# A change to a kernel

A Trainium2 kernel in raw Bass. Each change is traced through the code before it is run; then its result is given, and at the end why.

## The inputs

From the reference program:

~~~python
kernel_name = 'mk_adaln_d1_jaxref_r8_09df8c'
~~~

The reference program's inputs, by name, type and shape:

~~~text
L0_attn_x: float32 [32, 256, 128]
L0_attn_wq: float32 [128, 128]
L0_attn_wk: float32 [128, 128]
L0_attn_wv: float32 [128, 128]
L0_attn_wgq: float32 [128, 64]
L0_attn_wgk: float32 [128, 64]
L0_attn_wgv: float32 [128, 64]
L0_attn_r_out_w: float32 [64, 128]
L0_attn_gate_local_w: float32 [16, 8]
L0_attn_gate_remote_w: float32 [16, 8]
L0_attn_w_out: float32 [128, 128]
L0_ffn_gate_w1: float32 [128, 128]
L0_ffn_gate_b1: float32 [128]
L0_ffn_gate_w2: float32 [8, 128]
L0_ffn_gate_b2: float32 [8]
L0_ffn_W1: float32 [512, 128]
L0_ffn_b1: float32 [512]
L0_ffn_W2: float32 [128, 512]
L0_ffn_b2: float32 [128]
L0_ffn_TW1: float32 [8, 512, 128]
L0_ffn_Tb1: float32 [8, 512]
L0_ffn_TW2: float32 [8, 128, 512]
L0_ffn_Tb2: float32 [8, 128]
L0_c: float32 [32, 128]
L0_wmod: float32 [128, 768]
~~~

## The kernel

This version passes the check below. Parts that the changes do not touch are left out, as marked.

~~~python
from contextlib import ExitStack
import numpy as np
import concourse.bass as bass
from concourse import mybir
F32 = mybir.dt.float32
BF16 = mybir.dt.bfloat16
ALU = mybir.AluOpType
ACT = mybir.ActivationFunctionType
AX = mybir.AxisListType
P = 128
D = 128
H, HD = 16, 8
LH = 8
W = 32
NL = 64
E = 8
HALF = 2 * W
BIG = 1e30
def adaln_block(nc, ins, out):
    x_d = ins["L0_attn_x"]
    B, S, _ = x_d.shape
    F = ins["L0_ffn_W1"].shape[0]
    T = S // P
    NB = S // W
    BT = P // W
    POOL = S // NL
    G = H // 4
# ... lines 28 to 34 left out
    N_VBD = 16 * 4
    with ExitStack() as ctx:
        def sb(name, shape, dt=F32):
            return ctx.enter_context(nc.sbuf_tensor(name, shape, dt))
        def sem(name):
            return ctx.enter_context(nc.semaphore(name))
        SB = [ctx.enter_context(nc.psum_tensor(f"SB{k}", [P, 512], F32)) for k in range(4)]
        WB = [ctx.enter_context(nc.psum_tensor(f"WB{k}", [P, 512], F32)) for k in range(4)]
# ... lines 43 to 46 left out
        r_out = sb("r_out", [P, T, D])
        w_out_half = sb("w_out_half", [P, D])
        Pr = sb("Pr", [P, 4, 512])
# ... lines 50 to 53 left out
        PT = sb("PT", [P, G * 2 * S + 2 * P])
# ... lines 55 to 61 left out
        gate_w1T, gate_w2T = sb("gate_w1T", [P, D]), sb("gate_w2T", [P, E])
        gate_b1, gate_b2 = sb("gate_b1", [P, 1]), sb("gate_b2", [E, 1])
# ... lines 64 to 68 left out
        ident = sb("ident", [P, P])
# ... lines 70 to 81 left out
        saT, ca1T, sbT, cb1T, gbT = (sb(n, [P, B]) for n in ("saT", "ca1T", "sbT", "cb1T", "gbT"))
        GA = sb("GA", [P, B * D])
        x_all = sb("x_all", [P, B * S])
        h2T = sb("h2T", [P, B * S])
        hsum = sb("hsum", [P, B])
        st_a, st_d = sb("st_a", [P, T, 6]), sb("st_d", [P, T, 6])
        mv_a, mv_d = sb("mv_a", [P, T, 2]), sb("mv_d", [P, T, 2])
        ve_a, ve_d = sb("ve_a", [P, T]), sb("ve_d", [P, T])
        rstd_a, rstd_d = sb("rstd_a", [P, T]), sb("rstd_d", [P, T])
        minus_one, neg_d, shift_d = sb("minus_one", [P, T]), sb("neg_d", [P, T]), sb("shift_d", [P, T])
        xn_a, xn_d = sb("xn_a", [P, T, D]), sb("xn_d", [P, T, D])
        hT, hpT = sb("hT", [P, S]), sb("hpT", [P, NL])
# ... lines 94 to 99 left out
        GQT, GKT = sb("GQT", [P, S]), sb("GKT", [NL, NL])
        GKBD = sb("GKBD", [P, LH, NL])
        V_rows = sb("V_rows", [P, T, D])
# ... lines 103 to 105 left out
        PlA, PlB = sb("PlA", [P, 1, LH * W]), sb("PlB", [P, 2, LH * W])
        PL = sb("PL", [P, LG, S + P])
        tg = sb("tg", [P, 2, S])
        rden, a_loc, a_gated = sb("rden", [P, S]), sb("a_loc", [P, S]), sb("a_gated", [P, S])
        rlden, rem_n = sb("rlden", [P, P]), sb("rem_n", [P, P])
# ... lines 111 to 121 left out
        (mod_loaded, attn_loaded, w_loaded, tw_loaded, x_loaded, mask_ready, zeros_ready, head_ready, silu_exp,
         silu_ready, siluT_done, siluT_ready, mod_done, mod_ready, ga_ready, ga_stored, ga_loaded,
         attn_w_ready, masks_ready, wT_done, wT_ready) = (sem(n) for n in (
# ... lines 125 to 128 left out
        (stat_a, aggr_a, eps_a, rstd_a_s, xn_a_s, xT_done, hT_ready, hp_ready, qk_done, qt_ready, km_ready,
         k_ready, neg_ready, shift_ready, pts_ready, gqk_done, gq_ready, gkbd_ready) = (sem(n) for n in (
             "stat_a", "aggr_a", "eps_a", "rstd_a_s", "xn_a_s", "xT_done", "hT_ready", "hp_ready", "qk_done",
             "qt_ready", "km_ready", "k_ready", "neg_ready", "shift_ready", "pts_ready", "gqk_done", "gq_ready", "gkbd_ready"))
        (s_ready, mx_ready, s_sub, p_ready, gv_done, gvbd_ready, v_done, vrows_ready, v_stored, vbd_loaded,
         ls_ready, lmx_ready,
         ls_sub, pl_ready, gates_done, tg_ready) = (sem(n) for n in (
# ... lines 136 to 138 left out
        (pt_done, pt_copied, lpt_done, lpt_copied, pv_done, rden_ready, a_ready, ag_ready, lpv_done, rlden_ready,
         remn_ready, rem_done, remg_ready, att_ready, y_done, yga_ready, x1_ready) = (sem(n) for n in (
# ... lines 141 to 143 left out
        (stat_d, aggr_d, eps_d, rstd_d_s, xn_d_s, x2T_done, h2T_ready, hid_done, hid_summed) = (
            sem(n) for n in ("stat_d", "aggr_d", "eps_d", "rstd_d_s", "xn_d_s", "x2T_done", "h2T_ready",
# ... lines 146 to 154 left out
        def at_least(eng, s, value):
            if not isinstance(value, int) or value > 0:
                eng.wait_ge(s, value)
        def bank_free(eng, it, *users):
            for lag, s, per, n in users:
                b = it - lag
                if isinstance(it, int) and not 0 <= b < B:
                    continue
                at_least(eng, s, per * b + n)
                return
        def pipeline(eng, step, after=None):
# ... lines 166 to 175 left out
        def has(it, lag):
            return not isinstance(it, int) or 0 <= it - lag < B
# ... lines 178 to 202 left out
        def _(sp):
            def load_x(b):
                sp.dma_start(x_all[:, bass.ds(b * S, S)].rearrange("p (t d) -> p t d", t=T),
                             x_d[bass.ds(b, 1)].rearrange("b (t p) d -> p (b t) d", p=P)).then_inc(x_loaded, 16)
            def load(weights, loaded):
                for dst, src in weights:
                    sp.dma_start(dst[:] if not isinstance(dst, bass.AP) else dst, src).then_inc(loaded, 16)
# ... lines 210 to 212 left out
            def step(it):
# ... lines 214 to 217 left out
                if has(it, 1):
                    sp.wait_ge(vrows_ready, it)
                    sp.dma_start(v_dram.rearrange("(t p) h n -> p t (h n)", p=P), V_rows[:]).then_inc(v_stored, 16)
                    sp.wait_ge(v_stored, 16 * it)
                    sp.wait_ge(pv_done, it)
                    for h in range(4):
                        sp.dma_start(VBD[W * h:W * h + W, :, h, :], v_dram[:, h, :].rearrange("(k c) n -> c k n", c=W)
                                     ).then_inc(vbd_loaded, 16)
# ... lines 226 to 234 left out
            with sp.Fori(0, NG) as g:
                for j in range(GB):
                    sp.wait_ge(o_ready, g * GB + (j + 1))
                    sp.dma_start(out[bass.ds(g * GB + j, 1)].rearrange("b (t p) d -> p (b t) d", p=P),
                                 o_sb[j % 2][:].rearrange("p (t d) -> p t d", t=T)).then_inc(stored[j % 2], 16)
# ... lines 240 to 242 left out
        def _(pool):
            nc.gpsimd.memset(ident[:], 0.0).then_inc(mask_ready, 1)
            pool.wait_ge(mask_ready, 1)
            nc.gpsimd.affine_select(out=ident[:], in_=ident[:], compare_op=ALU.not_equal, fill=1.0, base=0,
# ... lines 247 to 250 left out
            nc.gpsimd.memset(r_out[:], 0.0).then_inc(zeros_ready, 1)
# ... lines 252 to 261 left out
            def inv_std(b, aggr, mv, ve, eps, rstd, rstd_s):
                pool.wait_ge(aggr, T * (b + 1))
                nc.gpsimd.tensor_tensor(ve[:], mv[:, :, 1], eps_row[:], ALU.add).then_inc(eps, 1)
                pool.wait_ge(eps, b + 1)
                nc.gpsimd.tensor_tensor(rstd[:], ve[:], minus_half[:], ALU.pow).then_inc(rstd_s, 1)
            def step(it):
                if has(it, 1):
                    b = it - 1
                    pool.wait_ge(k_ready, b + 1)
                    nc.gpsimd.tensor_tensor(KM[:, :, W:KW], bc(K_ch[:], [P, 4, S], 1), bc(bd_scale[:], [P, 4, S], 2), ALU.mult
                                            ).then_inc(km_ready, 1)
# ... lines 273 to 280 stand in the diff
                    pool.wait_ge(aggr_d, T * (b + 1))
                    nc.gpsimd.tensor_tensor(ve_d[:], mv_d[:, :, 1], eps_row[:], ALU.add).then_inc(eps_d, 1)
                    nc.gpsimd.tensor_tensor(neg_d[:], mv_d[:, :, 0], minus_one[:], ALU.mult).then_inc(neg_ready, 1)
                    pool.wait_ge(eps_d, b + 1)
                    nc.gpsimd.tensor_tensor(rstd_d[:], ve_d[:], minus_half[:], ALU.pow).then_inc(rstd_d_s, 1)
# ... lines 286 to 291 stand in the diff
                    for i in range(2):
                        pool.wait_ge(pt_copied, 4 * b + 2 * (i + 1))
                        pair = slice(2 * i, 2 * i + 2)
                        nc.gpsimd.tensor_tensor(PT_sum[:, pair, :], both[:, pair, 0, :], both[:, pair, 1, :], ALU.add
                                                ).then_inc(pts_ready, 1)
                if has(it, 3):
                    b = it - 3
                    pool.wait_ge(yga_ready, b + 1)
                    xb = x_all[:, bass.ds(b * S, S)]
                    nc.gpsimd.tensor_tensor(xb, xb, y_ga[:], ALU.add).then_inc(x1_ready, 1)
                if has(it, 2):
                    b = it - 2
                    pool.wait_ge(ag_ready, b + 1)
                    pool.wait_ge(remg_ready, b + 1)
                    at_least(pool, y_done, b)
                    nc.gpsimd.tensor_tensor(attT[:], a_gated[:], rem_g[:], ALU.add).then_inc(att_ready, 1)
            def after(it):
                if it == 0:
                    pool.wait_ge(head_ready, 1)
                if it == 1:
                    pool.wait_ge(ga_ready, 1)
                    pool.dma_start(ga_dram, ga_row).then_inc(ga_stored, 16)
                    pool.wait_ge(ga_stored, 16)
                    pool.dma_start(GA[:], bc(ga_dram.rearrange("b d -> (b d)"), [P, B * D], 0)).then_inc(ga_loaded, 16)
# ... lines 316 to 318 left out
            pipeline(pool, step, after)
        @block.scalar
        def _(act):
            act.wait_ge(mod_loaded, N_MOD)
            nc.scalar.activation(silu_a[:], c_rows[:], ACT.Exp, scale=-1.0).then_inc(silu_exp, 1)
            act.wait_ge(siluT_done, 1)
            nc.scalar.copy(siluT[:], WB[1][:, 0:B]).then_inc(siluT_ready, 1)
# ... lines 326 to 331 stand in the diff
                    act.wait_ge(qk_done, b + 1)
                    at_least(act, km_ready, b)
# ... lines 334 to 367 stand in the diff
                    at_least(act, x2T_done, b)
# ... lines 369 to 398 stand in the diff
                    nc.scalar.copy(W1T[:], WB[3][:]).then_inc(wT_ready, 1)
                    act.wait_ge(wT_done, 2)
                    nc.scalar.copy(W2T[:].rearrange("p c h -> p (c h)"), WB[3][:]).then_inc(wT_ready, 1)
                    act.wait_ge(wT_done, 3)
                    nc.scalar.copy(gate_w1T[:], WB[3][:, 0:P]).then_inc(wT_ready, 1)
                    nc.scalar.copy(gate_w2T[:], WB[3][:, P:P + E]).then_inc(wT_ready, 1)
            pipeline(act, step, after)
            with act.Fori(0, NG) as g:
                for j in range(GB):
# ... lines 408 to 410 left out
                    for c in range(FC):
                        nc.scalar.activation(u[j % 2][:, c, :], WB[2 * (j % 2) + c // 2][:, (c % 2) * S:(c % 2 + 1) * S],
                                             ACT.Gelu_apprx_tanh, bias=mb1T[:, c, bass.ds(g * GB + j, 1)]
                                             ).then_inc(gelu_done, 1)
        @block.vector
        def _(dve):
            n = [0]
            chain = sem("setup_chain")
# ... lines 419 to 425 left out
            then(nc.vector.tensor_scalar(silu_b[:], silu_a[:], 1.0, None, ALU.add))
            then(nc.vector.reciprocal(silu_c[:], silu_b[:]))
            nc.vector.tensor_tensor(silu_b[:], silu_c[:], c_rows[:], ALU.mult).then_inc(silu_ready, 1)
# ... lines 429 to 434 left out
            def modulation():
                dve.wait_ge(mod_done, 1)
                for dst, k, add in ((saT, 0, 0.0), (ca1T, 1, 1.0), (sbT, 2, 0.0), (cb1T, 3, 1.0)):
                    nc.vector.tensor_scalar(dst[:], WB[0][:, k * B:(k + 1) * B], add, None, ALU.add).then_inc(mod_ready, 1)
            def stats(src, st, stat, mv, aggr, b):
                for t in range(T):
                    nc.vector.bn_stats(st[:, t, :], src[:, t * D:(t + 1) * D]).then_inc(stat, 1)
                dve.wait_ge(stat, T * (b + 1))
                nc.vector.memset(wait_carrier[:], 0.0)
                for t in range(T):
                    nc.vector.bn_aggr(mv[:, t, :], st[:, t, :]).then_inc(aggr, 1)
            def normed(src, mv, rstd, xn, xn_s):
                for t in range(T):
                    nc.vector.tensor_scalar(xn[:, t, :], src[:, t * D:(t + 1) * D], mv[:, t, 0:1], rstd[:, t:t + 1],
                                            ALU.subtract, ALU.mult).then_inc(xn_s, 1)
            def maximum(b, k):
                dve.wait_ge(s_ready, 4 * b + (k + 1))
                nc.vector.tensor_reduce(mx[:, k, :], SB[k][:].rearrange("p (h j) -> p h j", h=8), AX.X, ALU.max
                                        ).then_inc(mx_ready, 1)
            def lowered(b, k):
                dve.wait_ge(mx_ready, 4 * b + (k + 1))
                at_least(dve, pt_done, 4 * b + (k - 3))
                nc.vector.tensor_tensor(Pr[:, k, :].rearrange("p (w h c) -> p h w c", w=2, h=8),
                                        SB[k][:].rearrange("p (h w c) -> p h w c", w=2, h=8),
                                        bc(mx[:, k, :], [P, 8, 2, W], 2, 2), ALU.subtract).then_inc(s_sub, 1)
            latent_tiles = ((0, PlA, W), (1, PlB, NL))
            def latent_maximum(b, t, m):
                dve.wait_ge(ls_ready, 2 * b + (t + 1))
                nc.vector.tensor_reduce(lmx[:, t, :], WB[1 - t][:, 0:LH * m].rearrange("p (h j) -> p h j", h=LH),
                                        AX.X, ALU.max).then_inc(lmx_ready, 1)
            def latent_lowered(b, t, pl, m):
                dve.wait_ge(lmx_ready, 2 * b + (t + 1))
                at_least(dve, lpt_done, 2 * b)
                nc.vector.tensor_tensor(pl[:].rearrange("p k (h n) -> p h k n", n=W),
                                        WB[1 - t][:, 0:LH * m].rearrange("p (h k n) -> p h k n", h=LH, n=W),
                                        bc(lmx[:, t, :], [P, LH, m // W, W], 2, 2), ALU.subtract).then_inc(ls_sub, 1)
            def output_times_ga(b):
                dve.wait_ge(y_done, b + 1)
                if isinstance(b, int) and b == 0:
                    dve.wait_ge(ga_loaded, 16)
                at_least(dve, x1_ready, b)
                nc.vector.tensor_tensor(y_ga[:].rearrange("p (t d) -> p t d", t=T),
                                        WB[3][:, 0:S].rearrange("p (t d) -> p t d", t=T),
                                        bc(GA[:, bass.ds(b * D, D)], [P, T, D], 1), ALU.mult).then_inc(yga_ready, 1)
            def step(it):
# ... lines 480 to 504 stand in the diff
                    at_least(dve, lpv_done, b)
                    nc.vector.tensor_tensor(GVBD[:].rearrange("p k g (h d) -> p (k g) h d", h=4),
# ... lines 507 to 546 stand in the diff
                if m < 8:
                    dst = mW1[:, :, m * 64:(m + 1) * 64].rearrange("p b r -> p r b")
                    base = W1T[:, m * 64:(m + 1) * 64]
                else:
                    c, half = divmod(m - 8, 2)
                    dst = mW2[:, c, :, half * 64:half * 64 + 64].rearrange("p b r -> p r b")
                    base = W2T[:, c, half * 64:half * 64 + 64]
                nc.vector.tensor_tensor(dst, psum, bc(base, [P, 64, GB], 2), ALU.add).then_inc(mixed, 1)
            def experts(g0, g1, done):
# ... lines 556 to 558 left out
                nc.vector.tensor_scalar(gT[:, cols], WB[1][0:E, 0:n_b] if g0 == 0 else SB[0][0:E, 0:n_b], 1.0 / S,
                                        gate_b2[:], ALU.mult, ALU.add).then_inc(g_ready, 1)
                dve.wait_ge(g_done, done + 2)
                rows, biases = (WB[1], SB[3]) if g0 == 0 else (SB[1], SB[2])
                for g in range(g0, g1):
                    nc.vector.tensor_tensor(Gd[:, g * J * GB:(g + 1) * J * GB].rearrange("p (j b) -> p j b", j=J),
                                            bc(rows[:, (g - g0) * GB:(g - g0 + 1) * GB], [P, J, GB], 1),
                                            bc(jmask[:], [P, J, GB], 2), ALU.mult).then_inc(g_ready, 1)
                dve.wait_ge(g_done, done + 3)
                for c in range(FC):
                    nc.vector.tensor_scalar(mb1T[:, c, cols], biases[:, c * n_b:(c + 1) * n_b], b1_col[:, c:c + 1], None,
                                            ALU.add).then_inc(g_ready, 1)
                then(nc.vector.tensor_scalar(mb2T[:, cols], biases[:, FC * n_b:(FC + 1) * n_b], b2_col[:], None, ALU.add))
                nc.vector.tensor_tensor(gmb2T[:, cols], mb2T[:, cols], gbT[:, cols], ALU.mult).then_inc(g_ready, 1)
            def after(it):
# ... lines 574 to 579 left out
                if it == 0:
# ... lines 581 to 587 left out
                    nc.vector.tensor_scalar(w_out_half[:], w_out[:], 0.5, None, ALU.mult).then_inc(attn_w_ready, 1)
# ... lines 589 to 610 left out
                    nc.vector.memset(wait_carrier[:], 0.0).then_inc(masks_ready, 1)
            pipeline(dve, step, after)
            def out_row(g, j):
# ... lines 614 to 616 left out
                nc.vector.tensor_tensor(o_sb[j % 2][:], SB[2 + j % 2][:, 0:S], x_all[:, bass.ds((g * GB + j) * S, S)],
                                        ALU.add).then_inc(o_ready, 1)
            def group(g, last):
                for m in range(8, 16):
                    mixed_rows(g, m)
                for j in range(GB):
# ... lines 623 to 625 left out
                    nc.vector.tensor_scalar(fT[j % 2][:], SB[j % 2][:, 0:S], gbT[:, bass.ds(g * GB + j, 1)],
                                            gmb2T[:, bass.ds(g * GB + j, 1)], ALU.mult, ALU.add).then_inc(fT_ready, 1)
# ... lines 628 to 640 left out
        def _(pe):
            mm = nc.tensor.matmul
            pe.wait_ge(mask_ready, 2)
            pe.wait_ge(silu_ready, 1)
            nc.tensor.transpose(WB[1][:, 0:B], silu_b[:], ident[0:B, 0:B]).then_inc(siluT_done, 1)
# ... lines 646 to 649 left out
            mm(WB[2][0:B, 0:D], siluT[:], wmod[:, 2 * D:3 * D], start=True, stop=True).then_inc(mod_done, 1)
# ... lines 651 to 660 left out
            def ffn1(g, j):
# ... lines 662 to 665 left out
                for c in range(FC):
                    if j == 0:
                        pe.wait_ge(mixed, g * 16 + max(2 * (c + 1), 5 + c // 2))
                    last = mm(WB[2 * (j % 2) + c // 2][:, (c % 2) * S:(c % 2 + 1) * S], mW1[:, j, c * P:(c + 1) * P],
                              h2T[:, bass.ds((g * GB + j) * S, S)], start=True, stop=True)
                last.then_inc(ffn1_done, 1)
            def ffn2(g, j):
# ... lines 673 to 675 left out
                for c in range(FC):
                    if j == 0:
                        pe.wait_ge(mixed, g * 16 + 8 + max(2 * (c + 1), 5))
                    last = mm(SB[j % 2][:, 0:S], mW2[:, c, j, :], u[j % 2][:, c, :], start=(c == 0), stop=(c == FC - 1))
                last.then_inc(ffn2_done, 1)
            def final_T(g, j):
                pe.wait_ge(fT_ready, g * GB + (j + 1))
                if j >= 2:
                    pe.wait_ge(o_ready, g * GB + (j - 1))
                for t in range(T):
                    last = nc.tensor.transpose(SB[2 + j % 2][:, t * P:(t + 1) * P], fT[j % 2][:, t * P:(t + 1) * P], ident[:])
                last.then_inc(fin_done, 1)
            def projections(it):
                b = it - 1
                pe.wait_ge(hT_ready, b + 1)
                bank_free(pe, it, (2, ls_sub, 2, 2))
# ... lines 692 to 698 stand in the diff
                if isinstance(it, int) and it == 1:
                    pe.wait_ge(attn_w_ready, 1)
                if isinstance(it, int) and it == 2:
                    pe.wait_ge(wT_ready, 4)
                for t in range(T):
                    last = mm(WB[3][:, t * D:(t + 1) * D], hT[:, t * P:(t + 1) * P], wv[:], start=True, stop=True)
                last.then_inc(v_done, 1)
            def scores(it):
# ... lines 707 to 718 stand in the diff
                       bc(win_bf[rows, 0:HALF], [W, 8, HALF], 1), start=True, stop=False, skip_group_check=True)
                for g in range(G):
                    rows = slice(W * g, W * g + W)
                    mm(SB[g][0:W, 0:4 * HALF].rearrange("p (h j) -> p h j", h=4)[:, :, 0:W], row_sel[rows, 0:W],
                       bc(win_bf[rows, HALF:HALF + W], [W, 4, W], 1), start=False, stop=False, skip_group_check=True)
                for t in range(T):
                    for q in range(BT):
                        blk = BT * t + q
                        for g in range(G):
                            rows = slice(W * g, W * g + W)
                            last = mm(SB[g][W * q:W * q + W, 4 * HALF * t:4 * HALF * (t + 1)].rearrange("p (h j) -> p h j", h=4),
                                      QT[rows, W * blk:W * blk + W], KM[rows, :, W * blk:W * blk + HALF],
# ... lines 731 to 745 stand in the diff
                bank_free(pe, it, (1, qt_ready, 1, 1))
                for g in range(LG):
                    nc.tensor.transpose(WB[0][:, g * P:(g + 1) * P], PlA[:, 0, g * P:(g + 1) * P], ident[:])
                for g in range(LG):
                    last = nc.tensor.transpose(WB[0][:, (2 + g) * P:(3 + g) * P], PlB[:, 0, g * P:(g + 1) * P], ident[:])
                last.then_inc(lpt_done, 1)
                bank_free(pe, it, (1, gq_ready, 2, 2))
                for g in range(LG):
                    last = nc.tensor.transpose(WB[1][:, g * P:(g + 1) * P], PlB[:, 1, g * P:(g + 1) * P], ident[:])
                last.then_inc(lpt_done, 1)
            def values(it):
                b = it - 2
                pe.wait_ge(pt_copied, 4 * (b + 1))
                pe.wait_ge(vbd_loaded, N_VBD * (b + 1))
                pe.wait_ge(tg_ready, b + 1)
                for kb in range(NB):
                    for g in range(G):
                        o = g * 2 * S + kb * W
                        if kb < NB - 1:
                            pt = PT[:, o:o + 2 * (S + W)].rearrange("p (k s) -> p k s", k=2)[:, :, 0:W]
                            dst = WB[2][W * g:W * g + W, kb * W:kb * W + HALF].rearrange("p (k s) -> p k s", k=2)
                        else:
                            pt, dst = PT[:, o:o + W], WB[2][W * g:W * g + W, kb * W:kb * W + W]
                        mm(dst, VBD[:, kb].rearrange("p h (d g) -> p g (h d)", g=G)[:, g, :], pt, start=(kb == 0),
                           stop=(kb == NB - 1), skip_group_check=True)
                pe.wait_ge(pts_ready, T * (b + 1))
                for g in range(G):
                    last = mm(WB[2][W * g:W * g + W, S:2 * S], ones_bd[:], PT_sum[:, g, :], start=False, stop=True,
                              skip_group_check=True)
                last.then_inc(pv_done, 1)
            def latent_values(it):
                b = it - 2
                pe.wait_ge(lpt_copied, 2 * (b + 1))
                pe.wait_ge(gvbd_ready, b + 1)
                for den in range(2):
                    for k in range(2):
                        for t in range(k, T):
                            for g in range(LG):
                                q = (LG * t + g) * W
                                last = mm(WB[0][q:q + W, den * P:(den + 1) * P], ones_bd[:] if den else GVBD[:, k, g, :],
                                          PL[:, g, (t + k) * P:(t + k + 1) * P], start=(den == 0 and k == 0),
                                          stop=(k == t), skip_group_check=True)
                last.then_inc(lpv_done, 1)
            def gates(it):
                bank_free(pe, it, (2, a_ready, 1, 1))
                if isinstance(it, int) and it == 1:
                    pe.wait_ge(ga_ready, 1)
                for k in range(2):
# ... lines 794 to 826 stand in the diff
                    bank_free(pe, it, (1, vrows_ready, 1, 1))
                    for t in range(T):
                        last = mm(WB[3][:, t * P:(t + 1) * P], attT[:, t * P:(t + 1) * P], w_out_half[:], start=True,
# ... lines 830 to 868 stand in the diff
                pe.wait_ge(hid_summed, g1 * GB)
                bank = WB[1] if g0 == 0 else SB[0]
                mm(bank[0:E, 0:n_b], gate_w2T[:], hsum[:, cols], start=True, stop=True).then_inc(g_done, 1)
                if g1 == NG:
                    ffn1(0, 0)
                pe.wait_ge(g_ready, ready + 1)
                rows, biases = (WB[1], SB[3]) if g0 == 0 else (SB[1], SB[2])
                mm(rows[:, 0:n_b], e_rows[:].rearrange("e k j -> e (k j)"), gT[:, cols], start=True, stop=True
                   ).then_inc(g_done, 1)
                for c in range(FC):
                    mm(biases[:, c * n_b:(c + 1) * n_b], tb1[:, c * P:(c + 1) * P], gT[:, cols], start=True, stop=True)
                mm(biases[:, FC * n_b:(FC + 1) * n_b], tb2[:], gT[:, cols], start=True, stop=True).then_inc(g_done, 1)
            def after(it):
                if it == B + 1:
                    experts(0, 1, 0)
                if it == B + 2:
                    pe.wait_ge(tw_loaded, N_TW)
                    pe.wait_ge(g_ready, N_G0)
                    pe.wait_ge(yga_ready, B)
# ... lines 888 to 898 left out
                if it == 1:
                    pe.wait_ge(w_loaded, N_W)
                    pe.wait_ge(vrows_ready, 1)
# ... lines 902 to 910 left out
                    nc.tensor.transpose(WB[3][:, P:P + E], gate_w2, ident[0:E, 0:E]).then_inc(wT_done, 1)
# ... lines 912 to 958 left out
~~~

## The check

Each version is built for the chip and then run in the instruction-level simulator with its race detector on. The run must end, and the outputs must be finite and agree with the reference within bounds. A version can fail by a data race, a semaphore race, a deadlock, NaN or inf, wrong values, a read of memory that it has not written, or a refusal by the build. The simulator fills memory that was never written with NaN and refuses most reads of bytes that still belong to an earlier tile.

## Change 1, to the kernel above

~~~diff
--- before.py
+++ after.py
@@ -273,8 +273,6 @@
                     pool.wait_ge(gq_ready, 2 * (b + 1))
                     nc.gpsimd.tensor_tensor(GKBD[0:NL], bc(GKT[:], [NL, LH, NL], 1),
                                             bc(head[0:NL, 0:LH], [NL, LH, NL], 2), ALU.mult).then_inc(gkbd_ready, 1)
-                if has(it, 0):
-                    inv_std(it, aggr_a, mv_a, ve_a, eps_a, rstd_a, rstd_a_s)
                 if has(it, 4):
                     b = it - 4
                     at_least(pool, xn_d_s, T * b)
@@ -286,6 +284,8 @@
                     pool.wait_ge(rstd_d_s, b + 1)
                     pool.wait_ge(neg_ready, b + 1)
                     nc.gpsimd.tensor_tensor(shift_d[:], neg_d[:], rstd_d[:], ALU.mult).then_inc(shift_ready, 1)
+                if has(it, 0):
+                    inv_std(it, aggr_a, mv_a, ve_a, eps_a, rstd_a, rstd_a_s)
                 if has(it, 2):
                     b = it - 2
                     both = PT[:, 0:G * 2 * S].rearrange("p (g k s) -> p g k s", g=G, k=2)
@@ -326,6 +326,12 @@
             def probs(b, k):
                 act.wait_ge(s_sub, 4 * b + (k + 1))
                 nc.scalar.activation(Pr[:, k, :], Pr[:, k, :], ACT.Exp).then_inc(p_ready, 1)
+            def probs_copy(b, q):
+                act.wait_ge(pt_done, 4 * b + (q + 1))
+                nc.scalar.copy(PT[:, q * 2 * S:(q + 1) * 2 * S], SB[q][:]).then_inc(pt_copied, 1)
+            def latent_exp(b, t, pl):
+                act.wait_ge(ls_sub, 2 * b + (t + 1))
+                nc.scalar.activation(pl[:], pl[:], ACT.Exp).then_inc(pl_ready, 1)
             def step(it):
                 if has(it, 1):
                     b = it - 1
@@ -334,34 +340,32 @@
                     nc.scalar.copy(K_ch[:], WB[0][:, S:2 * S]).then_inc(k_ready, 1)
                     at_least(act, gates_done, b)
                     nc.scalar.copy(QT[:], WB[0][:, 0:S]).then_inc(qt_ready, 1)
-                if has(it, 2):
-                    probs(it - 2, 1)
-                if has(it, 1):
                     act.wait_ge(gqk_done, b + 1)
                     nc.scalar.activation(GQT[0:NL], WB[1][0:NL, 0:S], ACT.Copy, scale=SCALE / POOL).then_inc(gq_ready, 1)
+                    at_least(act, gkbd_ready, b)
                     nc.scalar.copy(GKT[:], WB[1][0:NL, S:S + NL]).then_inc(gq_ready, 1)
                 if has(it, 2):
-                    probs(it - 2, 2)
-                if has(it, 1):
-                    b = it - 1
-                    act.wait_ge(v_done, b + 1)
-                    at_least(act, vbd_loaded, N_VBD * b)
-                    nc.scalar.copy(V_rows[:].rearrange("p t n -> p (t n)"), WB[3][:, 0:T * D]).then_inc(vrows_ready, 1)
-                if has(it, 2):
-                    probs(it - 2, 3)
-                if has(it, 2):
                     b = it - 2
-                    if isinstance(it, int) and it == 2:
-                        act.wait_ge(ga_stored, 16)
+                    probs(b, 1)
                     act.wait_ge(lpt_done, 2 * b + 1)
                     nc.scalar.copy(PL[:, :, 0:S].rearrange("p g (t s) -> p t g s", t=T),
                                    WB[0][:].rearrange("p (t g s) -> p t g s", t=T, g=LG)).then_inc(lpt_copied, 1)
                     act.wait_ge(lpt_done, 2 * b + 2)
                     nc.scalar.copy(PL[:, :, S:S + P],
                                    WB[1][:, 0:2 * P].rearrange("p (g s) -> p g s", g=LG)).then_inc(lpt_copied, 1)
-                    for q in range(4):
-                        act.wait_ge(pt_done, 4 * b + (q + 1))
-                        nc.scalar.copy(PT[:, q * 2 * S:(q + 1) * 2 * S], SB[q][:]).then_inc(pt_copied, 1)
+                    if isinstance(it, int) and it == 2:
+                        act.wait_ge(ga_stored, 16)
+                    probs_copy(b, 0)
+                    probs(b, 2)
+                    probs(b, 3)
+                    probs_copy(b, 1)
+                if has(it, 1):
+                    b = it - 1
+                    act.wait_ge(v_done, b + 1)
+                    at_least(act, vbd_loaded, N_VBD * b)
+                    nc.scalar.copy(V_rows[:].rearrange("p t n -> p (t n)"), WB[3][:, 0:T * D]).then_inc(vrows_ready, 1)
+                if has(it, 2):
+                    probs_copy(it - 2, 2)
                 if has(it, 4):
                     b = it - 4
                     act.wait_ge(shift_ready, b + 1)
@@ -369,30 +373,37 @@
                     for t in range(T):
                         nc.scalar.activation(xn_d[:, t, :], x_all[:, bass.ds(b * S + t * D, D)], ACT.Identity,
                                              scale=rstd_d[:, t:t + 1], bias=shift_d[:, t:t + 1]).then_inc(xn_d_s, 1)
-                    act.wait_ge(x2T_done, b + 1)
-                    nc.scalar.activation(h2T[:, bass.ds(b * S, S)], SB[0][:, 0:S], ACT.Identity,
-                                         scale=cb1T[:, bass.ds(b, 1)], bias=sbT[:, bass.ds(b, 1)]).then_inc(h2T_ready, 1)
-                    act.wait_ge(hid_done, b + 1)
-                    nc.scalar.activation(SB[1][:, 0:S], SB[1][:, 0:S], ACT.Relu, bias=gate_b1[:],
-                                         accum_out=hsum[:, bass.ds(b, 1)]).then_inc(hid_summed, 1)
+                if has(it, 2):
+                    probs_copy(it - 2, 3)
                 if has(it, 0):
                     act.wait_ge(xT_done, it + 1)
                     at_least(act, hp_ready, it)
                     if isinstance(it, int) and it == 0:
                         act.wait_ge(mod_ready, 4)
-                    nc.scalar.activation(hT[:], SB[0][:, 0:S], ACT.Identity, scale=ca1T[:, bass.ds(it, 1)],
+                    nc.scalar.activation(hT[:], SB[1][:, 0:S], ACT.Identity, scale=ca1T[:, bass.ds(it, 1)],
                                          bias=saT[:, bass.ds(it, 1)]).then_inc(hT_ready, 1)
                 if has(it, 1):
+                    latent_exp(it - 1, 0, PlA)
+                if has(it, 4):
+                    b = it - 4
+                    act.wait_ge(x2T_done, b + 1)
+                    nc.scalar.activation(h2T[:, bass.ds(b * S, S)], SB[0][:, 0:S], ACT.Identity,
+                                         scale=cb1T[:, bass.ds(b, 1)], bias=sbT[:, bass.ds(b, 1)]).then_inc(h2T_ready, 1)
+                if has(it, 1):
+                    latent_exp(it - 1, 1, PlB)
+                    probs(it - 1, 0)
+                if has(it, 4):
+                    b = it - 4
+                    act.wait_ge(hid_done, b + 1)
+                    nc.scalar.activation(SB[0][:, 0:S], SB[0][:, 0:S], ACT.Relu, bias=gate_b1[:],
+                                         accum_out=hsum[:, bass.ds(b, 1)]).then_inc(hid_summed, 1)
+                if has(it, 1):
                     b = it - 1
-                    for t, pl in ((0, PlA), (1, PlB)):
-                        act.wait_ge(ls_sub, 2 * b + (t + 1))
-                        nc.scalar.activation(pl[:], pl[:], ACT.Exp).then_inc(pl_ready, 1)
                     act.wait_ge(gates_done, b + 1)
                     at_least(act, ag_ready, b)
                     at_least(act, remg_ready, b)
                     nc.scalar.activation(tg[:].rearrange("p k s -> p (k s)"), WB[2][:], ACT.Tanh, scale=0.5
                                          ).then_inc(tg_ready, 1)
-                    probs(b, 0)
             def after(it):
                 if it == 1:
                     act.wait_ge(wT_done, 1)
@@ -480,25 +491,39 @@
                 tail = isinstance(it, int) and it >= B + 2
                 if tail and has(it, 3):
                     output_times_ga(it - 3)
+                if has(it, 4):
+                    dve.wait_ge(x1_ready, it - 4 + 1)
+                    stats(x_all[:, bass.ds((it - 4) * S, S)], st_d, stat_d, mv_d, aggr_d, it - 4)
                 if has(it, 0):
                     dve.wait_ge(x_loaded, 16 * (it + 1))
                     stats(x_all[:, bass.ds(it * S, S)], st_a, stat_a, mv_a, aggr_a, it)
-                if has(it, 4):
-                    dve.wait_ge(x1_ready, it - 4 + 1)
-                    stats(x_all[:, bass.ds((it - 4) * S, S)], st_d, stat_d, mv_d, aggr_d, it - 4)
+                if has(it, 2):
+                    b = it - 2
+                    dve.wait_ge(lpv_done, b + 1)
+                    nc.vector.reciprocal(rlden[:], WB[0][:, P:2 * P]).then_inc(rlden_ready, 1)
+                    dve.wait_ge(rlden_ready, b + 1)
+                    at_least(dve, rem_done, b)
+                    nc.vector.tensor_tensor(rem_n[:], WB[0][:, 0:P], rlden[:], ALU.mult).then_inc(remn_ready, 1)
+                if has(it, 1):
+                    latent_maximum(it - 1, 0, W)
                 if has(it, 0):
                     dve.wait_ge(rstd_a_s, it + 1)
                     at_least(dve, xT_done, it)
                     normed(x_all[:, bass.ds(it * S, S)], mv_a, rstd_a, xn_a, xn_a_s)
                     if isinstance(it, int) and it == 0:
                         modulation()
-                if has(it, 2):
-                    b = it - 2
-                    dve.wait_ge(lpv_done, b + 1)
-                    nc.vector.reciprocal(rlden[:], WB[0][:, P:2 * P]).then_inc(rlden_ready, 1)
-                    dve.wait_ge(rlden_ready, b + 1)
-                    at_least(dve, rem_done, b)
-                    nc.vector.tensor_tensor(rem_n[:], WB[0][:, 0:P], rlden[:], ALU.mult).then_inc(remn_ready, 1)
+                if has(it, 1):
+                    latent_lowered(it - 1, *latent_tiles[0])
+                    latent_maximum(it - 1, 1, NL)
+                if has(it, 3) and not tail:
+                    output_times_ga(it - 3)
+                if has(it, 1):
+                    latent_lowered(it - 1, *latent_tiles[1])
+                if has(it, 0):
+                    dve.wait_ge(hT_ready, it + 1)
+                    at_least(dve, gv_done, it)
+                    nc.vector.tensor_reduce(hpT[:], hT[:].rearrange("p (n k) -> p n k", k=POOL), AX.X, ALU.add
+                                            ).then_inc(hp_ready, 1)
                 if has(it, 1):
                     b = it - 1
                     dve.wait_ge(gv_done, b + 1)
@@ -507,40 +532,33 @@
                                             bc(WB[1][:, 0:2 * LG * HD].rearrange("p (n d) -> p n d", d=HD), [P, 2 * LG, 4, HD], 2),
                                             bc(pool_bd[:].rearrange("p (h d) -> p h d", h=4), [P, 2 * LG, 4, HD], 1),
                                             ALU.mult).then_inc(gvbd_ready, 1)
-                if has(it, 3) and not tail:
-                    output_times_ga(it - 3)
-                if has(it, 1):
-                    b = it - 1
-                    for t, pl, m in latent_tiles:
-                        latent_maximum(b, t, m)
-                    for tile in latent_tiles:
-                        latent_lowered(b, *tile)
                 if has(it, 2):
                     b = it - 2
                     dve.wait_ge(pv_done, b + 2)
                     nc.vector.reciprocal(rden[:], WB[2][:, S:2 * S]).then_inc(rden_ready, 1)
                     dve.wait_ge(rden_ready, b + 1)
                     nc.vector.tensor_tensor(a_loc[:], WB[2][:, 0:S], rden[:], ALU.mult).then_inc(a_ready, 1)
-                if has(it, 0):
-                    dve.wait_ge(hT_ready, it + 1)
-                    nc.vector.tensor_reduce(hpT[:], hT[:].rearrange("p (n k) -> p n k", k=POOL), AX.X, ALU.add
-                                            ).then_inc(hp_ready, 1)
+                if has(it, 1):
+                    b = it - 1
+                    maximum(b, 0)
+                    lowered(b, 0)
                 if has(it, 2):
                     b = it - 2
-                    dve.wait_ge(a_ready, b + 1)
                     dve.wait_ge(tg_ready, b + 1)
+                    dve.wait_ge(rem_done, b + 1)
                     at_least(dve, att_ready, b)
-                    nc.vector.scalar_tensor_tensor(a_gated[:], tg[:, 0, :], 1.0, a_loc[:], ALU.add, ALU.mult).then_inc(ag_ready, 1)
-                    dve.wait_ge(rem_done, b + 1)
                     nc.vector.scalar_tensor_tensor(rem_g[:], tg[:, 1, :], 1.0, WB[3][:, 0:S], ALU.add, ALU.mult
                                                    ).then_inc(remg_ready, 1)
+                    dve.wait_ge(a_ready, b + 1)
+                    nc.vector.scalar_tensor_tensor(a_gated[:], tg[:, 0, :], 1.0, a_loc[:], ALU.add, ALU.mult).then_inc(ag_ready, 1)
                 if has(it, 1):
                     b = it - 1
-                    maximum(b, 0)
-                    for k in range(4):
-                        if k < 3:
-                            maximum(b, k + 1)
-                        lowered(b, k)
+                    maximum(b, 1)
+                    maximum(b, 2)
+                    lowered(b, 1)
+                    maximum(b, 3)
+                    lowered(b, 2)
+                    lowered(b, 3)
             def mixed_rows(g, m):
                 dve.wait_ge(mix_done, g * 16 + (m + 1))
                 psum = (WB if m < 8 else SB)[m % 4][:].rearrange("p (r b) -> p r b", b=GB)
@@ -692,7 +710,7 @@
                 mm(WB[0][:, S:2 * S], wk[:], hT[:], start=True, stop=True)
                 mm(WB[0][:, 0:S], wq[:], hT[:], start=True, stop=True).then_inc(qk_done, 1)
                 pe.wait_ge(hp_ready, b + 1)
-                bank_free(pe, it, (2, ls_sub, 2, 1))
+                bank_free(pe, it, (2, gvbd_ready, 1, 1))
                 mm(WB[1][0:NL, 0:S], wgq[:], hT[:], start=True, stop=True)
                 mm(WB[1][0:NL, S:S + NL], wgk[:], hpT[:], start=True, stop=True).then_inc(gqk_done, 1)
                 bank_free(pe, it, (3, remg_ready, 1, 1), (2, vrows_ready, 1, 1))
@@ -707,12 +725,10 @@
                 b = it - 1
                 pe.wait_ge(qt_ready, b + 1)
                 pe.wait_ge(km_ready, b + 1)
-                bank_free(pe, it, (0, hT_ready, 1, 1), (4, h2T_ready, 1, 1))
-                bank_free(pe, it, (4, hid_summed, 1, 1), (2, pt_copied, 4, 2))
+                bank_free(pe, it, (4, h2T_ready, 1, 1), (2, pt_copied, 4, 1))
+                bank_free(pe, it, (0, hT_ready, 1, 1), (2, pt_copied, 4, 2))
                 bank_free(pe, it, (2, pt_copied, 4, 3))
                 bank_free(pe, it, (2, pt_copied, 4, 4))
-                if isinstance(it, int) and it == 1:
-                    pe.wait_ge(masks_ready, 1)
                 for g in range(G):
                     rows = slice(W * g, W * g + W)
                     mm(SB[g][:].rearrange("p (n j) -> p n j", j=HALF), row_sel[rows, :],
@@ -731,15 +747,16 @@
                                       start=False, stop=True, skip_group_check=True)
                             if blk == NB - 1:
                                 last.then_inc(s_ready, 1)
-            def probs_T(it):
+            def probs_T(it, q):
                 b = it - 2
-                for q in range(4):
-                    pe.wait_ge(p_ready, 4 * b + (q + 1))
-                    for k in range(4):
-                        before, t = divmod(k, 2)
-                        o = (1 - before) * S + t * P
-                        last = nc.tensor.transpose(SB[q][:, k * P:(k + 1) * P], Pr[:, q, o:o + P], ident[:])
-                    last.then_inc(pt_done, 1)
+                pe.wait_ge(p_ready, 4 * b + (q + 1))
+                if q == 0:
+                    bank_free(pe, it, (5, hid_summed, 1, 1))
+                for k in range(4):
+                    before, t = divmod(k, 2)
+                    o = (1 - before) * S + t * P
+                    last = nc.tensor.transpose(SB[q][:, k * P:(k + 1) * P], Pr[:, q, o:o + P], ident[:])
+                last.then_inc(pt_done, 1)
             def latent_T(it):
                 b = it - 2
                 pe.wait_ge(pl_ready, 2 * (b + 1))
@@ -794,33 +811,39 @@
                     last = mm(WB[2][:, k * S:(k + 1) * S], gate_w[:, k, :], QT[:], start=True, stop=True)
                 last.then_inc(gates_done, 1)
             def latent_value_rows(it):
-                bank_free(pe, it, (2, lpt_copied, 2, 2), (1, gq_ready, 2, 2))
+                b = it - 1
+                pe.wait_ge(ls_sub, 2 * b + 1)
                 wgv_h = wgv[:].rearrange("p (g h d) -> p g h d", g=LG, h=4)
                 for k in range(2):
                     for h in range(4):
                         last = mm(WB[1][W * h:W * h + W, k * 16:(k + 1) * 16].rearrange("p (g d) -> p g d", g=LG),
                                   hpT[:, k * W:(k + 1) * W], wgv_h[:, :, h, :], start=True, stop=True)
                 last.then_inc(gv_done, 1)
-            def latent_scores(it):
+            def latent_scores(it, t, m):
                 b = it - 1
-                pe.wait_ge(gq_ready, 2 * (b + 1))
-                pe.wait_ge(gkbd_ready, b + 1)
-                for t, m in ((0, W), (1, NL)):
-                    if t == 0:
-                        pe.wait_ge(gvbd_ready, b + 1)
-                    else:
-                        bank_free(pe, it, (2, remn_ready, 1, 1), (1, qt_ready, 1, 1))
-                    mm(WB[1 - t][:, 0:8 * m].rearrange("p (h j) -> p h j", h=8), GQT[:, t * P:(t + 1) * P],
-                       GKBD[:, :, 0:m], start=True, stop=True).then_inc(ls_ready, 1)
+                if t == 0:
+                    if isinstance(it, int) and it == 1:
+                        pe.wait_ge(masks_ready, 1)
+                    pe.wait_ge(gq_ready, 2 * (b + 1))
+                    pe.wait_ge(gkbd_ready, b + 1)
+                    bank_free(pe, it, (2, lpt_copied, 2, 2))
+                else:
+                    bank_free(pe, it, (2, remn_ready, 1, 1), (1, qt_ready, 1, 1))
+                mm(WB[1 - t][:, 0:8 * m].rearrange("p (h j) -> p h j", h=8), GQT[:, t * P:(t + 1) * P],
+                   GKBD[:, :, 0:m], start=True, stop=True).then_inc(ls_ready, 1)
             def step(it):
                 if has(it, 1):
                     projections(it)
                 if has(it, 2):
                     latent_T(it)
-                    probs_T(it)
+                    probs_T(it, 0)
+                    probs_T(it, 1)
                     latent_values(it)
                 if has(it, 1):
-                    latent_value_rows(it)
+                    latent_scores(it, 0, W)
+                if has(it, 2):
+                    probs_T(it, 2)
+                    probs_T(it, 3)
                 if has(it, 3):
                     b = it - 3
                     pe.wait_ge(att_ready, b + 1)
@@ -830,39 +853,42 @@
                                   stop=True)
                     last.then_inc(y_done, 1)
                 if has(it, 1):
-                    latent_scores(it)
+                    latent_scores(it, 1, NL)
                 if has(it, 4):
                     pe.wait_ge(xn_d_s, T * (it - 4 + 1))
-                    bank_free(pe, it, (2, pt_copied, 4, 1), (5, h2T_ready, 1, 1))
+                    bank_free(pe, it, (2, pt_copied, 4, 1), (5, hid_summed, 1, 1))
                     for t in range(T):
                         last = nc.tensor.transpose(SB[0][:, t * P:(t + 1) * P], xn_d[:, t, :], ident[:])
                     last.then_inc(x2T_done, 1)
+                if has(it, 0):
+                    pe.wait_ge(xn_a_s, T * (it + 1))
+                    bank_free(pe, it, (2, pt_copied, 4, 2), (1, hT_ready, 1, 1))
+                    for t in range(T):
+                        last = nc.tensor.transpose(SB[1][:, t * P:(t + 1) * P], xn_a[:, t, :], ident[:])
+                    last.then_inc(xT_done, 1)
+                if has(it, 1):
+                    latent_value_rows(it)
                 if has(it, 2):
                     values(it)
+                if has(it, 1):
+                    scores(it)
+                if has(it, 2):
+                    pe.wait_ge(remn_ready, it - 2 + 1)
+                    bank_free(pe, it, (3, yga_ready, 1, 1), (1, vrows_ready, 1, 1))
+                    for t in range(T):
+                        last = mm(WB[3][:, t * P:(t + 1) * P], r_out[:, t, :], rem_n[:], start=True, stop=True)
+                    last.then_inc(rem_done, 1)
+                if has(it, 1):
+                    gates(it)
                 if isinstance(it, int) and it == B + 3:
                     for m in range(2, 4):
                         mix(0, m)
                 if has(it, 4):
                     b = it - 4
                     pe.wait_ge(h2T_ready, b + 1)
-                    bank_free(pe, it, (2, pt_copied, 4, 2), (5, hid_summed, 1, 1))
-                    mm(SB[1][:, 0:S], gate_w1T[:], h2T[:, bass.ds(b * S, S)], start=True, stop=True
+                    bank_free(pe, it, (1, s_sub, 4, 1))
+                    mm(SB[0][:, 0:S], gate_w1T[:], h2T[:, bass.ds(b * S, S)], start=True, stop=True
                        ).then_inc(hid_done, 1)
-                if has(it, 0):
-                    pe.wait_ge(xn_a_s, T * (it + 1))
-                    bank_free(pe, it, (4, h2T_ready, 1, 1), (2, pt_copied, 4, 1), (1, hT_ready, 1, 1))
-                    for t in range(T):
-                        last = nc.tensor.transpose(SB[0][:, t * P:(t + 1) * P], xn_a[:, t, :], ident[:])
-                    last.then_inc(xT_done, 1)
-                if has(it, 2):
-                    pe.wait_ge(remn_ready, it - 2 + 1)
-                    bank_free(pe, it, (3, yga_ready, 1, 1), (1, vrows_ready, 1, 1))
-                    for t in range(T):
-                        last = mm(WB[3][:, t * P:(t + 1) * P], r_out[:, t, :], rem_n[:], start=True, stop=True)
-                    last.then_inc(rem_done, 1)
-                if has(it, 1):
-                    scores(it)
-                    gates(it)
             def experts(g0, g1, ready):
                 cols = slice(g0 * GB, g1 * GB)
                 n_b = (g1 - g0) * GB
~~~

### Trace

1. The hunks, in order.
- Pool: the `inv_std` call for block `it` moves below the `has(it, 4)` block (aggr_a, eps_a, rstd_a_s).
- ACT: new helpers `probs_copy` and `latent_exp`. The body is reordered, and a wait on gkbd_ready is added before the GKT copy. The ga_stored wait moves below the two PL copies. hT is read from SB1 instead of SB0, and the gate Relu works on SB0 instead of SB1.
- DVE: reordered to stats_d, stats_a, rem_n, latent work, hpT, GVBD, a_loc, score work. hpT gains a wait on gv_done.
- PE projections: the WB1 guard becomes gvbd_ready.
- PE scores: new guards for SB0 and SB1; the masks_ready wait leaves.
- PE probs_T: split by q, with a hid_summed guard at q=0.
- PE latent_value_rows waits on ls_sub; latent_scores is split in two and takes masks_ready.
- PE step: reordered; xT goes to SB1, hid to SB0.

2. Initial count. DVE has `pv_done, b + 2`, while values increments once per block. SP at it=1 waits `pv_done, it` = 1 before any values call, so one early increment must exist in omitted lines. Then values at `it` brings pv_done to `it` = b+2. The constants agree.

3. SB0, middle trip it=10. probs_T(0) writes after hid_summed >= 6, which is block 5, the Relu of it=9. `probs_copy(8,0)` raises pt_copied to 33, and x2T waits 4*8+1 = 33. ACT reads SB0 for h2T (block 6, count 7), and scores waits h2T_ready >= 7. hid waits s_sub >= 4*9+1 = 37, which follows DVE's read of SB0. The Relu follows hid_done. The cycle is closed.
- Early: at it=1 nothing used SB0. At it=2 and 3 scores takes pt_copied 4(it-2)+1. At it=4 the lag-5 guard asks only for hid_summed >= 0, and no hid has run.
- Tail: x2T at B+2 waits hid_summed B-2, at B+3 B-1. hid there has h2T_ready and no scores before it. experts waits hid_summed for its blocks before writing SB0.

4. SB1, it=10. probs_T(1) waits p_ready 34, so s_sub 34 has passed. xT waits pt_copied 34. scores waits hT_ready 11, which is this step's hT. At it=1 xT waits hT_ready 1 and scores hT_ready 2. At it=B the first user is skipped and pt_copied 4(B-2)+2 applies. Closed by `bank_free(pe, it, (0, hT_ready, 1, 1), (2, pt_copied, 4, 2))`.

5. WB1, it=10. The new order is gq/gk, latent_T, score tile 0, value rows. projections waits gvbd_ready 9; latent_T waits gq_ready 20; tile 0 waits lpt_copied 18; value rows wait ls_sub 19, after DVE's max and subtraction of that bank. GVBD reads after gv_done 10.
 At it=B+1 the gq_ready guard is skipped and projections does not run. Can latent_T overwrite WB1 while DVE still reads it for GVBD of block B-1? pl_ready 2B does not cover it, because `latent_lowered(1)` precedes GVBD on DVE. But PE in step B ran hid with `bank_free(pe, it, (1, s_sub, 4, 1))`, so s_sub >= 4(B-1)+1, from an instruction behind GVBD on DVE. The Trainium skill's TensorE page calls DVE's queue strict FIFO. The PSUM page has engine-attached increments fire on completion; `maximum(b, 0)` lies between, and `lowered(b, 0)` waits for its completion. That closes it for B >= 4, and B is 32 here; groups of 64*GB = 512 columns imply GB = 8.

6. WB0. projections waits ls_sub 2(it-2)+2, the last reader. latent_T waits qt_ready, latent_values waits lpt_copied, and score tile 1 waits remn_ready it-1, after both DVE reads. At it=1 it takes qt_ready. At B+1 pl_ready 2B implies ls_sub 2B. Closed.

7. WB2 and WB3. values waits tg_ready for block it-2; gates waits a_ready it-1. WB3 runs v, V_rows copy, y (vrows_ready it), yga read, rem (yga_ready it-2), remg read, next v (remg_ready). For y in the tail att_ready implies remg. Closed.

8. SBUF reuse. GQT, KM and GKBD: rewrites follow gqk_done or qk_done of the next step, behind PE's earlier reads; the TensorE page has matmuls complete in program order. GKT: the new gkbd_ready wait orders ACT after Pool's read. hpT: value rows now read it late in the step, so DVE's rewrite needs gv_done it; `at_least(dve, gv_done, it)` is there. hT is rewritten after xT_done, behind all projections, and after hp_ready it. PT: pt_done 4b+1 follows values of b-1, which itself waited for Pool's sums. Pr: pt_done 4b+k-3. PlA and PlB: lpt_done 2b. tg: ag_ready and remg_ready. rem_g now precedes a_gated, with att_ready before both.

9. Deadlock, it=10, engines together. Projections need items of step 9 (hT, hp, ls_sub, gvbd, remg 8). ACT then gives qt and gq, and Pool km and gkbd. ACT `probs(8,1)` needs s_sub 34, from step 9. PE gives lpt, pt 33, pt 34 (needs p 34). ACT copies PL and PT quarter 0, then probs 2 and 3, quarter 1 and V_rows. PE runs latent_values, tile 0, probs_T 2 and 3, and y, which needs vrows; ACT reaches vrows needing only pt 34 and v_done. No cycle.
 DVE: stats, rem_n (lpv_done), latent max 0, normed (rstd_a_s; Pool needs only aggr_d before it), lowered 0, max 1 (tile 1 needs remn, done), y_ga (y_done). PE x2T needs xn_d, which ACT does after quarter 2. xT needs normed. ACT hT follows quarter 3. hpT needs hT and gv_done; value rows need ls_sub 19 and stand after xT. values needs pts and vbd. a_loc follows pv_done; scores needs h2T, which ACT issues after latent_exp 0. rem and gates need remn and a_ready. hid needs s_sub 37, and ACT's `probs(9,0)` needs the same. tg comes last and needs ag, remg; DVE gets these from rem_done. No cycle.

10. First trips. masks_ready now stops PE at tile 0 of it=1. DVE's step 1 already needed s_ready, which sat behind masks_ready in the passing order, so the increment belongs before DVE step 1. No cycle. WB0's modulation read is covered through mod_ready 4 and hT_ready 1.

11. Does the moved ga_stored wait leave ga_row open? It now guards the PT copies but not the PL copies at it=2. Where ga_row lives is left out. If it aliases PL, the copies would race the DMA; if it aliases PT, `act.wait_ge(ga_stored, 16)` still stands before the first PT write. No printed line shows a fault.

12. Statistics. mv_d is rewritten after x1_ready it-3, which Pool issues after waiting rstd_d_s and neg_ready of the earlier block. rstd_a is rewritten only after aggr_a, behind normed of the previous block. RAW on mx and lmx goes through mx_ready and lmx_ready.

13. No failure follows from the printed lines. The riskiest new access is latent_T's write to WB1 at it=B+1, closed by hid's s_sub wait at it=B. The residual doubt is the location of ga_row. The forecast is a pass.

Verdict before the run: it passes the check (chance of passing: 83 in 100).

### Result

The version passed the check. It also gave the right result on a Trainium2 chip.

## Why change 1 passed

A near version failed with a data race:

~~~text
RaceCondition: Single-core race (core 0)
READ(GKBD) without proper synchronization with prior op WRITE(GKBD) which is DVE instruction #45, but this READ is only synchronized with DVE instructions through #24.
Prior Instruction I-1091 : DVE TensorScalarPtr out=[dt.float32@GKBD_set+32768:[[512, 64], [1, 512]]] in=[dt.float32@Pr_set+131136:[[2048, 64], [0, 8], [1, 64]], 1, 1000000000000000000000000000000] op0=AluOpType.subtract reverse0=False op1=AluOpType.mult reverse1=False apply_transpose=False is_tensor_scalar_addr=False is_scalar_tensor_tensor=False is_tensor_tensor_scan=False negate_second_output=False  update:S[setup_chain]++1
[cut]
~~~

From that version to this one:

~~~diff
--- before.py
+++ after.py
@@ -730,6 +730,4 @@
                 bank_free(pe, it, (2, pt_copied, 4, 3))
                 bank_free(pe, it, (2, pt_copied, 4, 4))
-                if isinstance(it, int) and it == 1:
-                    pe.wait_ge(masks_ready, 1)
                 for g in range(G):
                     rows = slice(W * g, W * g + W)
@@ -825,4 +823,6 @@
                 b = it - 1
                 if t == 0:
+                    if isinstance(it, int) and it == 1:
+                        pe.wait_ge(masks_ready, 1)
                     pe.wait_ge(gq_ready, 2 * (b + 1))
                     pe.wait_ge(gkbd_ready, b + 1)
~~~

The place most easily broken is score tile 0 at `it == 1`. Its matmul reads `GKBD[:, :, 0:m]` on all 128 partitions, but Pool writes only `GKBD[0:NL]`, so `gkbd_ready` orders only partitions 0 to 63. The message shows who writes the rest: DVE #45, a setup op at offset 32768 with row 512, which is partition 64, count 64.

The starting kernel had no mask wait in `latent_scores`. Its `pe.wait_ge(gvbd_ready, b + 1)` met a step-1 DVE increment, behind the setup in DVE's program. This change removes that wait, and tile 0 stands ahead of `scores` in both kernels.

The near version still waited for `masks_ready` only in `scores`, so its GKBD read was ordered only through DVE #24. The message does not name the reader; it is likely tile 0. Moving the wait ahead of that matmul closes the race, and `scores` comes later on PE, so it stays covered.

The deciding rule, that every written part of a read operand needs its own ordering, comes from the message and the code. The setup write itself stands in left-out lines.

The trace in hindsight. The forecast was right, but the trace missed the main risk. Step 10 tested the moved wait only for a cycle. Step 8 treated GKBD only as reuse of Pool's write, never the setup write of partitions 64 to 127.

Step 9 is false twice. "needing only pt 34 and v_done": ACT also needs s_sub 36 and `vbd_loaded` 64*9 = 576. "Pool needs only aggr_d before it": at it=10 Pool also waits for k_ready 10, gq_ready 20, xn_d_s 12, and eps_d, rstd_d_s and neg_ready at 7. No cycle follows from either.

Steps 2 and 11 rested on left-out lines: the early `pv_done` increment and the place of `ga_row`. The pass reports no race for either, in the simulator.

To carry over. When a reorder drops a wait in front of a matmul's first trip, list every writer of the full operand, one-time setup of the other partitions included, and find a wait that covers each before that read.
